# A change to a kernel

A Trainium2 kernel in raw Bass. Each change is traced through the code before it is run; then its result is given, and at the end why.

## The inputs

The reference program's inputs, by name, type and shape:

~~~text
L0_attn_x: float32 [2, 2048, 256]
L0_attn_norm_w: float32 [256]
L0_attn_in_proj_w: float32 [1024, 256]
L0_attn_conv_w: float32 [512, 4]
L0_attn_conv_b: float32 [512]
L0_attn_x_proj_w: float32 [48, 512]
L0_attn_dt_proj_w: float32 [512, 16]
L0_attn_dt_proj_b: float32 [512]
L0_attn_A_log: float32 [512, 16]
L0_attn_D: float32 [512]
L0_attn_out_proj_w: float32 [256, 512]
L0_ffn_w1_w: float32 [1024, 256]
L0_ffn_w1_s: float32 [1024]
L0_ffn_w2_w: float32 [1024, 256]
L0_ffn_w2_s: float32 [1024]
L0_ffn_h1_w: float32 [1024, 1024]
L0_ffn_h1_s: float32 [1024]
L0_ffn_h2_w: float32 [1024, 1024]
L0_ffn_h2_s: float32 [1024]
L0_ffn_w3_w: float32 [256, 1024]
L0_ffn_w3_s: float32 [256]
~~~

## The kernel

This version passes the check below. Parts that the changes do not touch are left out, as marked.

~~~python
from contextlib import ExitStack
import concourse.bass as bass
from concourse import mybir
ALU = mybir.AluOpType
ACT = mybir.ActivationFunctionType
AX = mybir.AxisListType
F32 = mybir.dt.float32
F32R = mybir.dt.float32r
I32 = mybir.dt.int32
P = 128
T = 256
TT = T // P
# ... lines 13 to 15 left out
class Steps:
    def __init__(self, sem, names):
        self.sem, self.names = sem, list(names)
        self.per_chunk = len(self.names)
    def at(self, chunk, name):
        return chunk * self.per_chunk + (2 * self.per_chunk + self.names.index(name) + 1)
    def piece(self, chunk, index):
        return chunk * (16 * self.per_chunk) + index * 16 + (2 * self.per_chunk + 1) * 16
def build(nc, x, in_proj, x_proj, dt_proj, out_proj, w1, w2, h1, h2, w3, cols, w3_s, out):
    B, L, DM = x.shape
    R, DI = dt_proj.shape
    N = (x_proj.shape[1] - R) // 2
# ... lines 28 to 30 left out
    CHUNKS = B * L // T
    PER_SEQ = L // T
    assert B == 2 and PER_SEQ % 2 == 0 and N % 2 == 0 and (DT, KM, HM, TT) == (4, 2, 8, 2) and DM == T
    at, col_at = 0, {}
# ... lines 35 to 39 left out
    x_in = x.rearrange("b (c t p) d -> (b c) p t d", t=TT, p=P)
    x_out = out.rearrange("b (c t p) d -> (b c) p t d", t=TT, p=P)
    ctx = ExitStack()
    with ctx:
# ... lines 44 to 47 left out
        def sem(name):
            return ctx.enter_context(nc.semaphore(name))
# ... lines 50 to 66 left out
        xh = sb("xh", [P, TT, DM])
# ... lines 68 to 77 left out
        hn = e_sp[:, 0:2, :]
        hT = e_sp[:, 2:4, :]
        dtx = xdbl[AT_DT:AT_DT + R, :]
        all_stats = sb("stats", [P, 3, TT, 6])
        hstat, tstat, fstat = (all_stats[:, i, :, :] for i in range(3))
        moments = sb("moments", [P, 3, TT, 2])
        hmv, tmv, fmv = (moments[:, i, :, :] for i in range(3))
# ... lines 85 to 119 left out
        END_PIECES = LAYER_PIECES + TT * HM
        dA = [pb(f"dA{i}", [P, 2, T]) for i in range(2)]
        sT = [pb(f"sT{i}", [P, DI]) for i in range(TT)]
        hP = [pb(f"hP{i}", [P, 2, T]) for i in range(2)]
        fP = [pb(f"fP{i}", [P, 2, T]) for i in range(2)]
# ... lines 125 to 132 stand in the diff
        acc_vec = Steps(sem("acc_vec"), [f"y{t}_{n}" for n in range(N) for t in range(TT)])
        tail_vec = Steps(sem("tail_vec"),
                         ["y_d0", "y_d1", "yz0", "yz1", "o_add", "o_stats", "o_aggr", "x_stats", "x_aggr", "xf_lo"] + [f"b{m}" for i in B_ORDER for m in (2 * i, 2 * i + 1)])
        end_vec = Steps(sem("end_vec"),
                        ["stats", "aggr"])
        head_act = Steps(sem("head_act"),
                         ["hn", "hT", "halo", "u0", "u1", "cbase", "silu0", "silu1",
                          "zs", "dtx", "ct", "v0", "v1", "e", "l", "first_decay"])
        decay_act = Steps(sem("decay_act"), [f"{k}{n}" for n in range(N) for k in ("e01_", "e23_")])
        carry_act = Steps(sem("carry_act"), [f"h{n}" for n in range(N)])
        tail_act = Steps(sem("tail_act"),
# ... lines 144 to 146 left out
        end_act = Steps(sem("end_act"), [f"h2_{m}" for m in range(HM - 1)]
                        + ["gelu2_0", f"h2_{HM - 1}", "gelu2_1", "hi2_0", "hi2_1", "w3", "norm"])
        head_pe = Steps(sem("head_pe"), ["hT", "z0", "z1", "u0", "u1", "xp", "cT", "d0", "d1"])
        turn_pe = Steps(sem("turn_pe"), [f"t{t}_{n}" for n in range(N) for t in range(TT)])
        tail_pe = Steps(sem("tail_pe"),
                        ["yT0", "yT1", "out", "xfT"] + [f"a{i}" for i in range(HM // 2)] + [f"b{i}" for i in B_ORDER]
                        + [f"h1_{m}" for m in range(HM)])
        end_pe = Steps(sem("end_pe"), [f"h2_{m}" for m in range(HM)] + ["w3"])
        head_pool = Steps(sem("head_pool"), ["first_rate", "X"])
        ROOT = ["minus", "w", "h", "g", "s", "sw", "n", "r", "nmr"]
        head_ln = Steps(sem("head_ln"), ["minus", "w1", "v", "w", "h", "g", "s", "sw", "n", "r", "nmr", "mr"])
        tail_ln = Steps(sem("tail_ln"), [f"{s}_{k}" for s in "ox" for k in ROOT])
        end_ln = Steps(sem("end_ln"), ROOT)
        carry_pool = Steps(sem("carry_pool"), ["low", "high"])
        scan_pool = Steps(sem("scan_pool"), [f"{k}{n}" for n in range(N) for k in ("product", "dBu")])
        tail_pool = Steps(sem("tail_pool"), ["x1", "lo0_1", "lo0_0"])
        end_pool = Steps(sem("end_pool"), ["lo1_0", "lo1_1", "lo2_0", "lo2_1", "out", "sum"])
        xh_in = Steps(sem("xh_in"), ["dma"] * 15 + ["landed"])
        xt_in = Steps(sem("xt_in"), ["dma"] * 15 + ["landed"])
        b_stored = Steps(sem("b_stored"), ["dma"] * 15 + ["landed"])
        b_in = [Steps(sem(f"b_in{i}"), range(LOADS // 2)) for i in range(2)]
        out_stored = Steps(sem("out_stored"), ["dma"] * 15 + ["landed"])
        tail_piece_in = Steps(sem("tail_piece_in"), range(TAIL_PIECES))
        tail_piece_used = Steps(sem("tail_piece_used"), range(TAIL_PIECES))
        end_piece_in = Steps(sem("end_piece_in"), range(END_PIECES))
        end_piece_used = Steps(sem("end_piece_used"), range(END_PIECES))
        M = range(HM)
        last_pe = Steps(sem("last_pe"),
# ... lines 175 to 177 left out
        last_act = Steps(sem("last_act"),
# ... lines 179 to 184 left out
        last_vec = Steps(sem("last_vec"),
                         ["y_d0", "y_d1", "yz0", "yz1", "e1_lo6", "e1_lo7", "o_add", "o_stats", "o_aggr", "e2_lo0",
                          "x1", "x_stats", "x_aggr"] + [f"e2_lo{m}" for m in range(1, 7)] + ["xf_lo", "e2_lo7", "ab_p0"]
# ... lines 188 to 191 left out
        last_pool = Steps(sem("last_pool"), ["e1_lo_low", "e1_lo_mid"])
        last_ln = Steps(sem("last_ln"), [f"{s}_{k}" for s in "oxef" for k in ROOT])
        last_stored = sem("last_stored")
        first_vec = Steps(sem("first_vec"),
                          ["x_stats", "x_aggr"] + [f"tap{q}_{k}" for q in range(2) for k in range(CONV - 1)]
                          + ["sum0", "res0", "sum1", "res1", "delta0", "X0", "delta1", "X1"])
        first_act = Steps(sem("first_act"),
                          ["hn", "halo", "hT", "u0", "base0", "u1", "base1", "silu0", "zs0", "silu1", "zs1",
                           "dtx", "v0", "e0", "v1", "e1", "ct", "l0", "l1"])
        first_pe = Steps(sem("first_pe"), ["hT", "u0", "u1", "z0", "z1", "xp", "d0", "d1", "cT"])
# ... lines 202 to 231 left out
        def start(eng, *steps):
            for s in steps:
                eng.sem_inc(s.sem, 2 * s.per_chunk)
        def iterate(engine, body):
            body(0, 0, 0, scan=True, head=True)
            body(1, 1, 1, scan=True, head=True, tail=True)
            for c in range(2, CHUNKS - 1):
                body(c, c % 2, c % 3, scan=True, head=True, tail=True, end=True,
# ... lines 240 to 245 stand in the diff
            return (n + third) % 3
        def slot_before(c, n):
            return (c, n - 3) if n >= 3 else (c - 1, n - 3 + N)
        USES = (["yT0", "yT1", "out"] + [f"h2_{m}" for m in range(HM)] + ["xfT", "w3"] + [f"a{i}" for i in range(HM // 2)]
                + [f"b{i}" for i in B_ORDER] + [f"h1_{m}" for m in range(HM)])
        def ring(par, use):
            return fP[(par + USES.index(use)) % 2]
        def last_reader(c, use, tail=True, end=True):
            def reader(c, name):
                if name[:2] == "yT":
                    return tail_vec, c - 1, f"yz{name[2]}"
                if name == "out":
                    return tail_vec, c - 1, "o_add"
                if name == "xfT":
                    return tail_vec, c - 1, "xf_lo"
# ... lines 261 to 266 left out
                return (tail_act if name[0] == "a" else tail_vec), c - 1, f"{name[0]}{2 * int(name[1:]) + 1}"
            assert len(USES) % 2 == 1
            at = USES.index(use) - 2
            while at >= 0:
                of_end = USES[at] == "w3" or USES[at].startswith("h2")
                if end if of_end else tail:
# ... lines 273 to 275 left out
        LAST = CHUNKS - 1
        def is_last(f):
            return isinstance(f, int) and f == LAST - 1
# ... lines 279 to 303 left out
        def _(sp):
            start(sp, xh_in, xt_in, out_stored, tail_piece_in, end_piece_in)
            sp.sem_inc(tail_piece_in.sem, 30 * TAIL_PIECES)
            sp.sem_inc(end_piece_in.sem, 30 * END_PIECES)
            sp.dma_start(xh[:, :, :], x_in[0]).then_inc(xh_in.sem, 16)
# ... lines 309 to 329 left out
            sp.wait_ge(first_act.sem, first_act.at(0, "hn"))
            sp.dma_start(xh[:, :, :], x_in[1]).then_inc(xh_in.sem, 16)
# ... lines 332 to 341 left out
            def body(c, par, third, scan=False, head=False, tail=False, end=False, prepare=False,
                     seq_start=None, head_seq_start=None):
                if isinstance(c, int) and c == 1:
                    sp.wait_ge(flag_set, 2)
                    some_lo[0] = sp.value_load(some_inexact[0:1, 0:1], min_val=0, max_val=1)
                if end:
                    with sp.If(some_lo[0] != 0):
# ... lines 349 to 352 left out
                                sp.dma_start(piece, tiles_of(h2)[m, q]).then_inc(end_piece_in.sem, 16)
                        for t in range(TT):
                            with sp.Fori(0, HM) as k:
                                sp.wait_ge(end_piece_used.sem,
                                           end_piece_used.at(c - 2, 0) - 1 + LAYER_PIECES + t * HM + k)
                                sp.dma_start(w_piece[:, :], w3.rearrange("(k p) n -> k p n", p=P)[k])\
# ... lines 359 to 364 stand in the diff
                            sp.wait_ge(end_piece_used.sem, end_piece_used.at(c - 2, END_PIECES - 1))
                            sp.wait_ge(tail_piece_used.sem, tail_piece_used.at(c - 1, 0) - 1 + m)
                            sp.dma_start(piece, tiles_of(w1)[m, 0]).then_inc(tail_piece_in.sem, 16)
                        for half in (1, 0):
                            for m in range(HM // 2):
                                sp.wait_ge(tail_piece_used.sem,
# ... lines 371 to 374 left out
                                sp.wait_ge(tail_piece_used.sem,
                                           tail_piece_used.at(c - 1, 2 * HM) - 1 + q + m * pairs)
                                sp.dma_start(piece, tiles_of(h1)[m, q]).then_inc(tail_piece_in.sem, 16)
                    with sp.Else():
                        sp.nop()
# ... lines 380 to 388 stand in the diff
            iterate(sp, body)
            def stream_end(g):
                with sp.Fori(0, HM) as m:
                    for q in range(pairs):
                        sp.wait_ge(tail_piece_used.sem, tail_piece_used.at(g, TAIL_PIECES - 1))
# ... lines 394 to 419 left out
            sp.wait_ge(out_stored.sem, out_stored.at(LAST - 2, "landed"))
            sp.wait_ge(last_stored, 16 * (1 + TT))
        @block.gpsimd
        def _(pool):
# ... lines 424 to 473 left out
            def carry_in(c, half, first):
                rows = slice(half * N // 2, (half + 1) * N // 2)
                def clear():
                    pool.wait_ge(head_act.sem, head_act.at(c, "first_decay"))
# ... lines 478 to 481 left out
                def decayed():
                    pool.wait_ge(head_act.sem, head_act.at(c, "first_decay"))
# ... lines 484 to 487 left out
                if isinstance(first, bool):
# ... lines 489 to 498 left out
            def head_factors(h):
                    w, g, s, m = hsm[:, 4:6, :], hsm[:, 6:8, :], hsm[:, 8:10, :], hsm[:, 10, :]
                    rows = hsm[:, 0:4, :].rearrange("p (a b) t -> p a b t", b=2)
                    pool.tensor_tensor(m, hmv[:, :, 0], minus_one, ALU.mult).then_inc(head_ln.sem, 1)
                    pool.tensor_tensor(w[:, 0, :], hmv[:, :, 1], ln_eps, ALU.add).then_inc(head_ln.sem, 1)
                    pool.tensor_tensor(w[:, 1, :], hmv[:, :, 1], both_scale, ALU.mult).then_inc(head_ln.sem, 1)
                    pool.wait_ge(head_ln.sem, head_ln.at(h, "v"))
                    pool.tensor_tensor(w[:, 1, :], w[:, 1, :], both_eps, ALU.add).then_inc(head_ln.sem, 1)
                    root(head_ln, h, ["w", "h", "g", "s", "sw", "n", "r"], w, g, s, rows[:, :, 0, :])
# ... lines 508 to 516 stand in the diff
                    pool.tensor_tensor(mr[hp][:, :, :], hsm[:, 0:2, :],
                                       zeros[:, 0:2 * TT].rearrange("p (a t) -> p a t", t=TT),
                                       ALU.add).then_inc(head_ln.sem, 1)
                if hs == 28:
                    pool.wait_ge(head_vec.sem, head_vec.at(h, "delta"))
                    pool.wait_ge(carry_pool.sem, carry_pool.at(h - 1, "high"))
# ... lines 523 to 534 left out
            def tail_step(f, fp, hs):
                if hs in (5, 8):
                    s, row = ("o", 0) if hs == 5 else ("x", 6)
                    pool.wait_ge(tail_vec.sem, tail_vec.at(f, f"{s}_aggr"))
                    normal(tail_ln, f, f"{s}_", tmv, tsm, row)
                if hs == 7:
                    pool.wait_ge(tail_act.sem, tail_act.at(f, "o_norm"))
                    pool.wait_ge(out_stored.sem, out_stored.at(f - 2, "landed"))
                    pool.tensor_tensor(x1[fp][:, :, :], xt[:, :, :], o[:, :, :], ALU.add).then_inc(tail_pool.sem, 1)
                if hs == 20:
                    low_part(tail_act, f, "hi0_1", 1).then_inc(tail_pool.sem, 1)
                if hs == 22:
                    low_part(tail_act, f, "hi0_0", 0).then_inc(tail_pool.sem, 1)
            def end_step(g, gp, hs):
# ... lines 549 to 551 left out
                    low_part(end_act, g, f"hi2_{hs - 12}", hs - 12).then_inc(end_pool.sem, 1)
                if hs == 16:
                    pool.wait_ge(end_act.sem, end_act.at(g, "w3"))
                    pool.wait_ge(late_in, 16 * LATE)
                    pool.tensor_tensor(o[:, :, :], o[:, :, :], s_3[:, None, :].broadcast_to([P, TT, DM]),
                                       ALU.mult).then_inc(end_pool.sem, 1)
# ... lines 558 to 564 stand in the diff
                     seq_start=None, head_seq_start=None):
                for hs in range(HALVES):
                    n = hs // 2
                    if scan and hs == 9 and not (isinstance(c, int) and c == 0):
                        carry_in(c, 1, False if seq_start is None else seq_start)
                    if end and hs == 13:
                        end_step(c - 2, par, hs)
                    if tail and hs in (5, 7):
# ... lines 573 to 578 stand in the diff
                        tail_step(c - 1, 1 - par, hs)
                    if head:
                        head_step(c + 1, 1 - par, hs, prepare if head_seq_start is None else head_seq_start)
                    if head and hs >= HALVES - 2:
                        front(c + 1, 1 - par, (third + 1) % 3, hs - (HALVES - 2))
            def wait_first(steps, name):
                pool.wait_ge(steps.sem, steps.at(0, name))
            wait_first(first_vec, "x_aggr")
            head_factors(0)
# ... lines 588 to 599 left out
            for q in range(2):
                wait_first(first_vec, f"X{q}")
# ... lines 602 to 608 left out
            pool.sem_inc(head_pool.sem, head_pool.per_chunk)
            front(0, 0, 0, 1)
            iterate(pool, body)
            for name, rows, dst, free in (("low", slice(0, 4), last_set[0][:, :, :], (tail_vec, "yz1")),
# ... lines 613 to 619 left out
            pool.wait_ge(last_vec.sem, last_vec.at(0, "x_aggr"))
# ... lines 621 to 624 left out
            normal(last_ln, 0, "f_", hmv, hsm, 0)
        @block.tensor
        def _(pe):
# ... lines 628 to 634 left out
            def split_products(dst, w, cols_, hi, lo, ks, used, landed, chunk, piece, second=None):
# ... lines 636 to 638 left out
                for j, i in enumerate(ks if piece is None else range(len(ks))):
# ... lines 640 to 644 left out
                    else:
                        if i % 2 == 0:
                            pe.wait_ge(landed.sem, landed.piece(chunk, piece + i // 2))
# ... lines 648 to 656 left out
            def turn(c, third, n, t):
                if t == 0:
                    pe.wait_ge(scan_vec.sem, scan_vec.at(c, f"d23_{n}"))
                if n > 0:
                    pe.wait_ge(acc_vec.sem, acc_vec.at(c, f"y{t}_{n - 1}"))
                else:
                    pe.wait_ge(acc_vec.sem, acc_vec.at(c - 1, f"y{t}_{N - 1}"))
# ... lines 664 to 675 left out
            def head_step(h, hp, hs):
                if hs == 8:
                    pe.wait_ge(head_act.sem, head_act.at(h, "hn"))
                    pe.wait_ge(head_vec.sem, head_vec.at(h - 1, "delta"))
                    for k in range(KM):
                        for t in range(TT):
                            mm = pe.transpose(hP[0][:, k, t * P:(t + 1) * P], hn[:, t, k * P:(k + 1) * P],
                                              ident[:, :])
                    mm.then_inc(head_pe.sem, 1)
                if 10 <= hs < 14:
                    q = hs - 10
                    if q == 0:
                        pe.wait_ge(head_act.sem, head_act.at(h, "hT"))
                    elif q >= 2:
                        pe.wait_ge(head_vec.sem, head_vec.at(h, ("z0", "z1")[q - 2]))
# ... lines 691 to 695 left out
                if hs == 20:
                    pe.wait_ge(head_act.sem, head_act.at(h, "silu1"))
                    products(hP[1][0:XC, 0, :], lambda k: w_x[:, k, :], lambda k: uc[hp][:, k, :],
                             DT).then_inc(head_pe.sem, 1)
                if hs == 22:
                    pe.wait_ge(head_act.sem, head_act.at(h, "dtx"))
# ... lines 702 to 705 left out
                    for q in range(2):
                        if q == 1:
                            pe.wait_ge(head_act.sem, head_act.at(h, "ct"))
# ... lines 709 to 717 left out
            def branch(f, fp, which, i, stream):
                name = f"{'ab'[which]}{i}"
                if name == "a0":
                    pe.wait_ge(tail_vec.sem, tail_vec.at(f, "xf_lo"))
                steps, chunk, reader = last_reader(f + 1, name)
                pe.wait_ge(steps.sem, steps.at(chunk, reader))
                for t in range(2):
                    m = 2 * i + t
                    mm = split_products(ring(1 - fp, name)[:, t, :], (w_1, w_2)[which], slice(m * P, (m + 1) * P),
                                        xfT_hi, xfT_lo, range(KM), tail_piece_used, tail_piece_in, f,
                                        HM * which + 2 * (B_ORDER.index(i) if which else i) + t if stream else None)
# ... lines 729 to 758 left out
            def hidden2(g, gp, m, stream, tail):
# ... lines 760 to 763 left out
                steps, chunk, name = last_reader(g + 2, f"h2_{m}", tail=tail)
# ... lines 765 to 768 left out
            def last_product(g, gp, stream, tail):
                pe.wait_ge(end_pool.sem, end_pool.at(g, "lo2_0"))
                steps, chunk, name = last_reader(g + 2, "w3", tail=tail)
# ... lines 772 to 790 left out
            def tail_step(f, fp, hs):
                if hs == 2:
                    for i in range(2):
                        steps, chunk, name = last_reader(f + 1, f"yT{i}")
                        pe.wait_ge(steps.sem, steps.at(chunk, name))
                        for t in range(TT):
                            pe.wait_ge(acc_vec.sem, acc_vec.at(f, f"y{t}_{N - 1}"))
# ... lines 798 to 801 left out
                if hs == 3:
                    pe.wait_ge(tail_vec.sem, tail_vec.at(f, "yz1"))
# ... lines 804 to 818 left out
                parts = {15: (0, (0, 1)), 16: (0, (2, 3)), 17: (1, B_ORDER[:2]), 20: (1, B_ORDER[2:])}
# ... lines 820 to 840 left out
            def end_step(g, gp, hs, tail):
                if 3 <= hs < 11:
                    with pe.If(some_lo[0] != 0):
                        hidden2(g, gp, hs - 3, True, tail)
                    with pe.Else():
                        hidden2(g, gp, hs - 3, False, tail)
                if hs == 14:
                    with pe.If(some_lo[0] != 0):
                        last_product(g, gp, True, tail)
                    with pe.Else():
                        last_product(g, gp, False, tail)
            def body(c, par, third, scan=False, head=False, tail=False, end=False, prepare=False,
                     seq_start=None, head_seq_start=None):
                for hs in range(HALVES):
# ... lines 855 to 857 left out
                    if tail and n == 0:
                        turn(c - 1, (third + 2) % 3, N - 1, hs % 2)
                    if tail and hs == 3:
                        tail_step(c - 1, 1 - par, hs)
                    if end:
                        end_step(c - 2, par, hs, tail)
                    if tail and hs != 3:
                        tail_step(c - 1, 1 - par, hs)
                    if head:
# ... lines 867 to 869 left out
                    if isinstance(c, int) and c == 1 and hs == 0:
# ... lines 871 to 877 left out
            wait_first("hn")
            for k in range(KM):
                for t in range(TT):
                    mm = pe.transpose(hP[0][:, k, t * P:(t + 1) * P], hn[:, t, k * P:(k + 1) * P], ident[:, :])
# ... lines 882 to 911 left out
            pe.sem_inc(head_pe.sem, head_pe.per_chunk)
# ... lines 913 to 920 left out
            def streamed(dst, ks, second, used, landed, chunk, piece):
                for k in range(ks):
                    if k % 2 == 0:
                        pe.wait_ge(landed.sem, landed.piece(chunk, piece + k // 2))
# ... lines 925 to 933 left out
            def layer_tile(name, w, m, second, ready, used, landed, chunk, piece):
                dst = last_bank(name)[:, 0, :]
                wait_last(*last_free(name))
                def stream():
# ... lines 938 to 940 left out
                    streamed(dst, HM, second, used, landed, chunk, piece).then_inc(last_pe.sem, 1)
# ... lines 942 to 995 left out
            for i in range(2):
                pe.wait_ge(head_vec.sem, head_vec.at(LAST, "delta"))
                for t in range(TT):
                    pe.wait_ge(acc_vec.sem, acc_vec.at(LAST, f"y{t}_{N - 1}"))
# ... lines 1000 to 1036 left out
        def _(act):
            start(act, first_act, last_act, head_act, decay_act, carry_act, tail_act, end_act, b_stored, b_in[0], b_in[1])
            for landed in b_in:
                act.sem_inc(landed.sem, 30 * (LOADS // 2))
# ... lines 1041 to 1052 left out
            def staging_free(h, buf):
                if isinstance(h, int) and h == 1:
                    act.wait_ge(stage_marked, max(s for s in range(S_COUNT) if STAGE_BUF[s] == buf) + 1)
            def front(c, par, n, half):
# ... lines 1057 to 1059 left out
                if n >= 1:
                    act.wait_ge(scan_vec.sem, scan_vec.at(c, f"{read}{n - 1}"))
                else:
                    act.wait_ge(scan_vec.sem, scan_vec.at(c - 1, f"{read}{N - 1}"))
# ... lines 1064 to 1068 left out
            def keep(c, third, n):
                act.wait_ge(scan_vec.sem, scan_vec.at(c, f"d23_{n}"))
                act.copy(carry[:, n, :], S[slot(third, n)][:, :, T - 1]).then_inc(carry_act.sem, 1)
            def store_B(h, hp):
                act.wait_ge(head_act.sem, head_act.at(h, "dtx"))
                for landed in b_in:
                    act.wait_ge(landed.sem, landed.piece(h - 2, LOADS // 2 - 1))
                act.dma_start(b_rows[hp, :].rearrange("(n t) -> n t", n=N), xdbl[0:N, :]).then_inc(b_stored.sem, 16)
            def load_B(h, hp, q):
                if q == 0:
                    act.wait_ge(b_stored.sem, b_stored.at(h, "landed"))
# ... lines 1080 to 1092 left out
            def halo(h, first):
                ahead, last = u_ext[:, :, 0:CONV - 1], u_ext[:, :, T:T + CONV - 1]
                def clear():
                    act.wait_ge(carry_clear, 2)
                    act.wait_ge(head_vec.sem, head_vec.at(h - 1, "tap2"))
                    act.copy(ahead, zeros[:, :, None].broadcast_to([P, DT, CONV - 1])).then_inc(head_act.sem, 1)
                def shift():
                    act.wait_ge(head_vec.sem, head_vec.at(h - 1, "tap2"))
                    act.copy(ahead, last).then_inc(head_act.sem, 1)
                if isinstance(first, bool):
# ... lines 1103 to 1111 left out
            def head_step(h, hp, hs, first):
                if hs == 6:
                    act.wait_ge(head_ln.sem, head_ln.at(h, "nmr"))
                    normed(hn, xh, hsm, 2).then_inc(head_act.sem, 1)
                if hs == 9:
# ... lines 1117 to 1119 left out
                    a.then_inc(head_act.sem, 1)
                if hs == 10:
                    halo(h, first)
                if hs in (13, 14):
                    q = hs - 13
                    act.wait_ge(head_pe.sem, head_pe.at(h, f"u{q}"))
                    act.copy(u_ext[:, 2 * q:2 * q + 2, CONV - 1:], hP[(q + 1) % 2][:, :, :]).then_inc(head_act.sem, 1)
                if hs == 14:
                    act.wait_ge(head_act.sem, head_act.at(h, "u1"))
# ... lines 1129 to 1132 left out
                    a.then_inc(head_act.sem, 1)
                if hs == 21:
                    act.wait_ge(head_pe.sem, head_pe.at(h, "xp"))
                    act.wait_ge(head_pe.sem, head_pe.at(h - 1, "cT"))
                    act.wait_ge(b_stored.sem, b_stored.at(h - 1, "landed"))
                    act.copy(xdbl[:, :], hP[1][0:XC, 0, :]).then_inc(head_act.sem, 1)
                if hs == 22:
                    store_B(h, hp)
                if hs == 22:
                    act.wait_ge(head_pe.sem, head_pe.at(h, "cT"))
                    act.wait_ge(acc_vec.sem, acc_vec.at(h - 2, f"y{TT - 1}_{N - 1}"))
                    act.copy(CT[hp][:, :, :], hP[1][:, 1, 0:TT * XC].rearrange("p (t n) -> p t n", t=TT)[:, :, AT_C:XC])\
                       .then_inc(head_act.sem, 1)
                if hs in (23, 24):
# ... lines 1147 to 1154 left out
                    a.then_inc(head_act.sem, 1)
                if hs == 24:
                    act.wait_ge(head_act.sem, head_act.at(h, "v1"))
                    for q in range(2):
                        a = act.activation(hP[q][:, :, :], hP[q][:, :, :], ACT.Exp, scale=-1.0)
                    a.then_inc(head_act.sem, 1)
                if hs in (25, 29):
                    load_B(h, hp, (hs - 25) // 4)
                if hs == 28:
                    act.wait_ge(head_pool.sem, head_pool.at(h, "first_rate"))
                    act.activation(first_decay[:, :, :], first_decay[:, :, :], ACT.Exp).then_inc(head_act.sem, 1)
                if hs == 26:
                    act.wait_ge(head_vec.sem, head_vec.at(h, "res"))
                    for q in range(2):
                        a = act.activation(hP[q][:, :, :], hP[q][:, :, :], ACT.Ln, bias=1.0)
                    a.then_inc(head_act.sem, 1)
            def silus(h, hp, f, fp, head, tail):
                if tail:
# ... lines 1173 to 1176 left out
                if head:
                    act.wait_ge(head_vec.sem, head_vec.at(h, "tap2"))
                    staging_free(h, 3)
                    for q in range(2):
                        act.activation(uc[hp][:, 2 * q:2 * q + 2, :], hP[(q + 1) % 2][:, :, :],
                                       ACT.Silu).then_inc(head_act.sem, 1)
                    act.wait_ge(head_vec.sem, head_vec.at(h, "z1"))
                    act.activation(z[hp][:, :, :], z[hp][:, :, :], ACT.Silu).then_inc(head_act.sem, 1)
                act.preload_act_table_set(LN_EXP)
            def tail_step(f, fp, hs):
                if hs == 2:
                    act.wait_ge(xt_in.sem, xt_in.at(f, "landed"))
                    act.wait_ge(end_pool.sem, end_pool.at(f - 2, "sum"))
                    normed(o, xt, mr[fp], 0).then_inc(tail_act.sem, 1)
                if hs == 6:
                    act.wait_ge(tail_ln.sem, tail_ln.at(f, "o_nmr"))
                    normed(o, o, tsm, 0).then_inc(tail_act.sem, 1)
                if hs == 10:
                    act.wait_ge(tail_ln.sem, tail_ln.at(f, "x_nmr"))
                    normed(o, x1[fp], tsm, 6).then_inc(tail_act.sem, 1)
                if hs == 14:
                    act.wait_ge(tail_pe.sem, tail_pe.at(f, "xfT"))
                    act.copy(xfT_hi, ring(1 - fp, "xfT")[:, :, :]).then_inc(tail_act.sem, 1)
                if hs in (16, 17):
                    if hs == 16:
                        act.wait_ge(end_pool.sem, end_pool.at(f - 1, "lo2_1"))
                    for i in (2 * hs - 32, 2 * hs - 31):
                        act.wait_ge(tail_pe.sem, tail_pe.at(f, f"a{i}"))
                        for t in range(2):
# ... lines 1206 to 1215 stand in the diff
                if 25 <= hs < (31 if is_last(f) else 32):
                    m = hs - 25
                    if m == 0:
                        act.wait_ge(tail_pool.sem, tail_pool.at(f, "lo0_0"))
                    scaled(f, tail_act, tail_pe, f"h1_{m}", m, ring(1 - fp, f"h1_{m}"), c_("h1_s", m))
                if hs == 31 and not is_last(f):
                    m = HM - 1
                    gelu(f, tail_act, f"h1_{HM // 2 - 1}", 0)
                    scaled(f, tail_act, tail_pe, f"h1_{m}", m, ring(1 - fp, f"h1_{m}"), c_("h1_s", m))
                    round_half(f, tail_act, "gelu1_0", 0)
                    gelu(f, tail_act, f"h1_{m}", 1)
                    act.preload_act_table_set(LN_EXP)
# ... lines 1228 to 1259 left out
            def body(c, par, third, scan=False, head=False, tail=False, end=False, prepare=False,
                     seq_start=None, head_seq_start=None):
                for hs in range(HALVES):
                    n = hs // 2
                    if head and hs == 24:
                        head_step(c + 1, 1 - par, hs, prepare if head_seq_start is None else head_seq_start)
                    if scan and hs % 2 == 0 and n > 0:
                        keep(c, third, n - 1)
                    if tail and hs == 0:
                        keep(c - 1, (third + 2) % 3, N - 1)
                    if scan and n + 1 < N:
# ... lines 1271 to 1279 stand in the diff
                    if tail and hs == 22:
                        tail_step(c - 1, 1 - par, hs)
                    if scan and hs % 4 == 1 and hs < 24:
                        load_B(c, par, 2 + hs // 4)
                    if hs == 18:
                        silus(c + 1, 1 - par, c - 1, 1 - par, head, tail)
# ... lines 1286 to 1291 left out
            act.wait_ge(xh_in.sem, xh_in.at(0, "landed"))
            act.wait_ge(head_ln.sem, head_ln.at(0, "nmr"))
            normed(hn, xh, hsm, 2).then_inc(first_act.sem, 1)
# ... lines 1295 to 1313 left out
            for q in range(2):
                wait_first(first_vec, f"tap{q}_{CONV - 2}")
# ... lines 1316 to 1339 left out
            for q in range(2):
                wait_first(first_vec, f"res{q}")
# ... lines 1342 to 1345 left out
            act.sem_inc(head_act.sem, head_act.per_chunk)
            for half in range(2):
                wait_first(first_vec, f"delta{half}")
# ... lines 1349 to 1365 left out
            act.wait_ge(xt_in.sem, xt_in.at(LAST, "landed"))
# ... lines 1367 to 1399 left out
            act.preload_act_table_set("gelu_and_others")
            for i, scale in ((1, "h1_s"), (2, "h2_s")):
                wait_last(last_vec, "ab_lo7" if i == 1 else "f1_lo7")
                for m in range(HM):
                    gelu_tile((last_pe.sem, last_pe.at(0, f"f{i}_{m}")), f"f{i}", m,
                              last_bank(f"f{i}_{m}")[:, 0, :], c_(scale, m), i == 2)
        @block.vector
        def _(dve):
            start(dve, first_vec, last_vec, head_vec, scan_vec, acc_vec, tail_vec, end_vec)
            for half in range(2):
                dve.memset(dA[half][:, :, :], 0.0).then_inc(gaps_zero, 1)
            dve.wait_ge(cols_in, 16)
            def mark_stage(s):
                w, src, k = STAGES[s]
                n = SC // src.shape[1]
                on_pool = s in ON_POOL
                dve.wait_ge(stage_hi[on_pool], sum((i in ON_POOL) == on_pool for i in range(s + 1)))
# ... lines 1417 to 1421 left out
            def stats(steps, c, names, src, stat, mv):
                for t in range(TT):
                    a = dve.bn_stats(stat[:, t, :], src[:, t, :])
                a.then_inc(steps.sem, 1)
                dve.wait_ge(steps.sem, steps.at(c, names[0]))
                dve.memset(gate[:, :], 0.0)
                for t in range(TT):
                    a = dve.bn_aggr(mv[:, t, :], stat[:, t, :])
                a.then_inc(steps.sem, 1)
            def back(c, third, n, half):
# ... lines 1432 to 1438 left out
                a.then_inc(scan_vec.sem, 1)
            def gather(c, par, n, t):
                dve.wait_ge(turn_pe.sem, turn_pe.at(c, f"t{t}_{n}"))
                y, w = acc[:, t, :], CT[par][:, t, n:n + 1]
                if n == 0:
                    dve.wait_ge(head_act.sem, head_act.at(c, "ct"))
                    dve.wait_ge(tail_pe.sem, tail_pe.at(c - 1, "yT1"))
                    a = dve.tensor_scalar(y, sT[t][:, :], w, None, ALU.mult)
                else:
                    dve.wait_ge(acc_vec.sem, acc_vec.at(c, f"y{t}_{n - 1}"))
# ... lines 1449 to 1457 stand in the diff
                    dve.wait_ge(tail_pe.sem, tail_pe.at(h - 2, "out"))
                    for q in range(2):
                        dve.wait_ge(head_pe.sem, head_pe.at(h, f"z{q}"))
                        dve.tensor_scalar(z[hp][:, 2 * q:2 * q + 2, :], hP[(q + 1) % 2][:, :, :], 1.0, None,
                                          ALU.mult).then_inc(head_vec.sem, 1)
                if hs in (15, 16, 17):
                    k = hs - 15
                    if k == 0:
                        dve.wait_ge(head_act.sem, head_act.at(h, "cbase"))
                    else:
                        dve.wait_ge(head_vec.sem, head_vec.at(h, f"tap{k - 1}"))
# ... lines 1469 to 1472 left out
                    a.then_inc(head_vec.sem, 1)
                if hs == 25:
                    dve.wait_ge(head_act.sem, head_act.at(h, "e"))
# ... lines 1476 to 1479 left out
                    a.then_inc(head_vec.sem, 1)
                    dve.wait_ge(head_vec.sem, head_vec.at(h, "sum"))
# ... lines 1482 to 1485 left out
                    a.then_inc(head_vec.sem, 1)
                if hs == 27:
                    dve.wait_ge(head_act.sem, head_act.at(h, "l"))
# ... lines 1489 to 1491 left out
                    a.then_inc(head_vec.sem, 1)
            def split_input(f, fp):
                dve.wait_ge(tail_act.sem, tail_act.at(f, "xf_hi"))
                dve.tensor_tensor(xfT_lo, ring(1 - fp, "xfT")[:, :, :], xfT_hi.bitcast(F32),
                                  ALU.subtract).then_inc(tail_vec.sem, 1)
            def tail_step(f, fp, hs, head):
                if hs == 1:
                    for i in range(2):
                        dve.wait_ge(tail_pe.sem, tail_pe.at(f, f"yT{i}"))
                        for d in (2 * i, 2 * i + 1):
                            y = ring(1 - fp, f"yT{i}")[:, d % 2, :]
                            a = dve.scalar_tensor_tensor(y, uc[fp][:, d, :], c_("D", d), y, ALU.mult, ALU.add)
                        a.then_inc(tail_vec.sem, 1)
                    for i in range(2):
                        dve.wait_ge(tail_vec.sem, tail_vec.at(f, f"y_d{i}"))
                        dve.tensor_tensor(z[fp][:, 2 * i:2 * i + 2, :], ring(1 - fp, f"yT{i}")[:, :, :],
                                          z[fp][:, 2 * i:2 * i + 2, :], ALU.mult).then_inc(tail_vec.sem, 1)
                if hs == 4:
                    dve.wait_ge(tail_act.sem, tail_act.at(f, "o_base"))
# ... lines 1511 to 1524 stand in the diff
                            m = 2 * i + t
                            dve.scalar_tensor_tensor(Rw[:, m, :], ring(1 - fp, f"b{i}")[:, t, :], c_("w2_s", m),
                                                     Rw[:, m, :], ALU.mult, ALU.mult).then_inc(tail_vec.sem, 1)
            def end_step(g, gp, hs):
                if hs == 17:
                    dve.wait_ge(end_pool.sem, end_pool.at(g, "out"))
                    stats(end_vec, g, ("stats", "aggr"), o, fstat, fmv)
            def body(c, par, third, scan=False, head=False, tail=False, end=False, prepare=False,
                     seq_start=None, head_seq_start=None):
                for hs in range(HALVES):
# ... lines 1535 to 1537 left out
                    if hs % 2 == 0:
                        if scan and n >= 2:
                            gather(c, par, n - 2, 1)
                        if tail and n == 0:
                            gather(c - 1, 1 - par, N - 2, 1)
                    else:
                        if scan and n >= 1:
                            gather(c, par, n - 1, 0)
# ... lines 1546 to 1551 stand in the diff
                        end_step(c - 2, par, hs)
                    if tail:
                        tail_step(c - 1, 1 - par, hs, head)
                    if head:
                        head_step(c + 1, 1 - par, hs)
                    for s in stages_at(c, hs, MARK_AT):
                        mark_stage(s)
                    if isinstance(c, int) and c == 0 and hs == HALVES - 1:
# ... lines 1560 to 1566 left out
            dve.wait_ge(xh_in.sem, xh_in.at(0, "landed"))
            stats(first_vec, 0, ("x_stats", "x_aggr"), xh, hstat, hmv)
            for s in range(3):
                mark_stage(s)
            for q in range(2):
                for k in range(CONV - 1):
                    if k == 0:
                        wait_first(first_act, f"base{q}")
                    else:
                        wait_first(first_vec, f"tap{q}_{k - 1}")
# ... lines 1577 to 1581 left out
                    a.then_inc(first_vec.sem, 1)
            for s in range(3, 7):
                mark_stage(s)
            for q in range(2):
                pair = slice(2 * q, 2 * q + 2)
                wait_first(first_act, f"e{q}")
                dve.scalar_tensor_tensor(X[0][:, pair, :], hP[q][:, :, :], 1.0, delta[0][:, pair, :],
                                         ALU.add, ALU.subtract).then_inc(first_vec.sem, 1)
                wait_first(first_vec, f"sum{q}")
                dve.scalar_tensor_tensor(X[0][:, pair, :], X[0][:, pair, :], -1.0, hP[q][:, :, :],
                                         ALU.add, ALU.subtract).then_inc(first_vec.sem, 1)
            for q in range(2):
                pair = slice(2 * q, 2 * q + 2)
                wait_first(first_act, f"l{q}")
                dve.tensor_tensor(delta[0][:, pair, :], hP[q][:, :, :], X[0][:, pair, :],
                                  ALU.subtract).then_inc(first_vec.sem, 1)
                wait_first(first_vec, f"delta{q}")
                dve.tensor_tensor(X[0][:, pair, :], delta[0][:, pair, :], uc[0][:, pair, :],
                                  ALU.mult).then_inc(first_vec.sem, 1)
# ... lines 1601 to 1606 stand in the diff
                dve.wait_ge(steps.sem, steps.at(0, name))
            def low_tile(layer, m, second):
                wait_last(last_act, f"{layer}_h{m}")
                dve.tensor_tensor(last_lo(second, m), Rw[:, m, :], last_hi(second, m).bitcast(F32),
                                  ALU.subtract).then_inc(last_vec.sem, 1)
            def scaled_out(dst, banks, name):
# ... lines 1613 to 1637 left out
            stats(last_vec, 0, ("o_stats", "o_aggr"), o, tstat, tmv)
            low_tile("e2", 0, False)
            wait_last(last_act, "o_norm")
            dve.wait_ge(out_stored.sem, out_stored.at(LAST - 2, "landed"))
            dve.tensor_tensor(x1[1][:, :, :], xt[:, :, :], o[:, :, :], ALU.add).then_inc(last_vec.sem, 1)
            wait_last(last_vec, "x1")
            stats(last_vec, 0, ("x_stats", "x_aggr"), x1[1], tstat, tmv)
# ... lines 1645 to 1662 left out
            stats(last_vec, 0, ("e_stats", "e_aggr"), e_out, fstat, fmv)
# ... lines 1664 to 1678 left out
            stats(last_vec, 0, ("f_stats", "f_aggr"), f_out, hstat, hmv)
# ... lines 1680 to 1714 left out
~~~

## The check

Each version is built for the chip and then run in the instruction-level simulator with its race detector on. The run must end, and the outputs must be finite and agree with the reference within bounds. A version can fail by a data race, a semaphore race, a deadlock, NaN or inf, wrong values, a read of memory that it has not written, or a refusal by the build. The simulator fills memory that was never written with NaN and refuses most reads of bytes that still belong to an earlier tile. The race detector takes semaphore waits and drains, with what follows from them, as order. Queue order serves between TensorE's matmuls and transposes, except in the row-tile case below; on another engine it does not order a compute instruction's write after an earlier compute instruction's read, whatever the distance. It also counts as data races, when nothing orders them, two engines on one PSUM bank and 32-partition quadrant, reads included; two matmuls from different row tiles of one tiling mode into one bank and quadrant; and two Pool instructions in which different Q7 cores both read or both write the same 16 partitions, the cores being counted from each operand's start partition. A wait on an engine's compute instruction covers its earlier compute instructions. Most reads of SBUF or PSUM bytes last written under another tensor's name are refused, padding included.

## Change 1, to the kernel above

~~~diff
--- before.py
+++ after.py
@@ -125,8 +125,9 @@
         def c_(name, i, n=1):
             return col[:, col_at[name] + i:col_at[name] + i + n]
         B_ORDER = [(i + HM // 4) % (HM // 2) for i in range(HM // 2)]
+        ahead_vec = Steps(sem("ahead_vec"), ["x_stats", "x_aggr"])
         head_vec = Steps(sem("head_vec"),
-                         ["x_stats", "x_aggr", "z0", "z1", "tap0", "tap1", "tap2",
+                         ["z0", "z1", "tap0", "tap1", "tap2",
                           "sum", "res", "delta"])
         scan_vec = Steps(sem("scan_vec"),
                          [f"{k}{n}" for n in range(N) for k in ("d01_", "d23_")])
@@ -240,6 +241,8 @@
                      seq_start=(c % PER_SEQ == 0), head_seq_start=((c + 1) % PER_SEQ == 0))
             body(CHUNKS - 1, 1, (CHUNKS - 1) % 3, scan=True, tail=True, end=True)
         HALVES = 2 * N
+        def rows_ahead(c, hs, late):
+            return ([c + 1] if c < 2 and hs == 3 else []) + ([c + 2] if 1 <= c < CHUNKS - 2 and hs == late else [])
         def stages_at(c, hs, table):
             return table.get(hs, ()) if isinstance(c, int) and c == 0 else ()
         def slot(third, n):
@@ -359,6 +362,9 @@
                                   .then_inc(end_piece_in.sem, 16)
                     with sp.Else():
                         sp.nop()
+                if head and c + 2 < CHUNKS:
+                    sp.wait_ge(head_act.sem, head_act.at(c + 1, "hn"))
+                    sp.dma_start(xh[:, :, :], x_in[c + 2]).then_inc(xh_in.sem, 16)
                 if tail:
                     with sp.If(some_lo[0] != 0):
                         with sp.Fori(0, HM) as m:
@@ -380,9 +386,6 @@
                 if end:
                     sp.wait_ge(end_pool.sem, end_pool.at(c - 2, "sum"))
                     sp.dma_start(x_out[c - 2], x1[par][:, :, :]).then_inc(out_stored.sem, 16)
-                if head and not (isinstance(c, int) and c + 2 >= CHUNKS):
-                    sp.wait_ge(head_act.sem, head_act.at(c + 1, "hn"))
-                    sp.dma_start(xh[:, :, :], x_in[c + 2]).then_inc(xh_in.sem, 16)
                 if scan:
                     sp.wait_ge(tail_pool.sem, tail_pool.at(c - 1, "x1"))
                     sp.dma_start(xt[:, :, :], x_in[c]).then_inc(xt_in.sem, 16)
@@ -508,9 +511,6 @@
                     pool.tensor_tensor(rows[:, :, 1, :], m[:, None, :].broadcast_to([P, 2, TT]), rows[:, :, 0, :],
                                        ALU.mult).then_inc(head_ln.sem, 1)
             def head_step(h, hp, hs, first):
-                if hs == 3:
-                    pool.wait_ge(head_vec.sem, head_vec.at(h, "x_aggr"))
-                    head_factors(h)
                 if hs == 4:
                     pool.wait_ge(head_ln.sem, head_ln.at(h, "nmr"))
                     pool.wait_ge(tail_act.sem, tail_act.at(h - 2, "o_base"))
@@ -558,7 +558,7 @@
                 if hs == 18:
                     pool.wait_ge(end_vec.sem, end_vec.at(g, "aggr"))
                     normal(end_ln, g, "", fmv, fsm, 0)
-                if hs == 20:
+                if hs == 21:
                     pool.wait_ge(end_act.sem, end_act.at(g, "norm"))
                     pool.tensor_tensor(x1[gp][:, :, :], x1[gp][:, :, :], o[:, :, :], ALU.add).then_inc(end_pool.sem, 1)
             def body(c, par, third, scan=False, head=False, tail=False, end=False, prepare=False,
@@ -573,6 +573,9 @@
                         tail_step(c - 1, 1 - par, hs)
                     if scan and hs % 2 == 1 and n + 2 < N:
                         front(c, par, third, n + 2)
+                    for h in rows_ahead(c, hs, 20):
+                        pool.wait_ge(ahead_vec.sem, ahead_vec.at(h, "x_aggr"))
+                        head_factors(h)
                     if end and hs != 13:
                         end_step(c - 2, par, hs)
                     if tail and hs not in (5, 7):
@@ -1206,10 +1209,10 @@
                             m = 2 * i + t
                             act.activation(Rw[:, m, :], ring(1 - fp, f"a{i}")[:, t, :], ACT.Copy,
                                            scale=c_("w1_s", m)).then_inc(tail_act.sem, 1)
-                if hs in (20, 22):
-                    half = 1 if hs == 20 else 0
+                if hs in (19, 22):
+                    half = 1 if hs == 19 else 0
                     rows = slice(half * HM // 2, (half + 1) * HM // 2)
-                    if hs == 20:
+                    if hs == 19:
                         act.wait_ge(end_pe.sem, end_pe.at(f - 1, "w3"))
                     act.wait_ge(tail_vec.sem, tail_vec.at(f, f"b{(half + 1) * HM // 2 - 1}"))
                     act.copy(Ghi[:, rows, :], Rw[:, rows, :]).then_inc(tail_act.sem, 1)
@@ -1271,9 +1274,11 @@
                         front(c, par, n + 1, hs % 2)
                     if head and hs >= HALVES - 2:
                         front(c + 1, 1 - par, 0, hs % 2)
+                    if tail and hs == 19:
+                        tail_step(c - 1, 1 - par, hs)
                     if end:
                         end_step(c - 2, par, hs)
-                    if tail and hs != 22:
+                    if tail and hs not in (19, 22):
                         tail_step(c - 1, 1 - par, hs)
                     if head and hs != 24:
                         head_step(c + 1, 1 - par, hs, prepare if head_seq_start is None else head_seq_start)
@@ -1449,9 +1454,6 @@
                     a = dve.scalar_tensor_tensor(y, sT[t][:, :], w, y, ALU.mult, ALU.add)
                 a.then_inc(acc_vec.sem, 1)
             def head_step(h, hp, hs):
-                if hs == 3:
-                    dve.wait_ge(xh_in.sem, xh_in.at(h, "landed"))
-                    stats(head_vec, h, ("x_stats", "x_aggr"), xh, hstat, hmv)
                 if hs == 12:
                     if h == 1:
                         dve.wait_ge(stage_marked, max(s for s in range(S_COUNT) if STAGE_BUF[s] == 6) + 1)
@@ -1511,14 +1513,13 @@
                     dve.wait_ge(tail_pe.sem, tail_pe.at(f, "out"))
                     dve.tensor_tensor(o[:, :, :], ring(1 - fp, "out")[:, :, :], o[:, :, :],
                                       ALU.add).then_inc(tail_vec.sem, 1)
-                if hs == 5:
                     dve.wait_ge(tail_vec.sem, tail_vec.at(f, "o_add"))
                     stats(tail_vec, f, ("o_stats", "o_aggr"), o, tstat, tmv)
                 if hs == 8:
                     dve.wait_ge(tail_pool.sem, tail_pool.at(f, "x1"))
                     stats(tail_vec, f, ("x_stats", "x_aggr"), x1[fp], tstat, tmv)
-                if hs in (19, 21):
-                    for i in B_ORDER[hs - 19:hs - 17]:
+                if hs in (19, 20, 21):
+                    for i in {19: B_ORDER[:2], 20: B_ORDER[2:3], 21: B_ORDER[3:]}[hs]:
                         dve.wait_ge(tail_act.sem, tail_act.at(f, f"silu{2 * i // (HM // 2)}"))
                         dve.wait_ge(tail_pe.sem, tail_pe.at(f, f"b{i}"))
                         for t in range(2):
@@ -1546,6 +1547,9 @@
                         if tail and n == 0:
                             gather(c - 1, 1 - par, N - 1, 0)
                             gather(c - 1, 1 - par, N - 1, 1)
+                    for h in rows_ahead(c, hs, 13):
+                        dve.wait_ge(xh_in.sem, xh_in.at(h, "landed"))
+                        stats(ahead_vec, h, ("x_stats", "x_aggr"), xh, hstat, hmv)
                     if tail and hs == 15:
                         split_input(c - 1, 1 - par)
                     if end:
@@ -1601,6 +1605,7 @@
             for s in range(7, FIRST_BODY):
                 mark_stage(s)
             wait_first(first_vec, "X1")
+            dve.sem_inc(ahead_vec.sem, ahead_vec.per_chunk)
             dve.sem_inc(head_vec.sem, head_vec.per_chunk)
             iterate(dve, body)
             def wait_last(steps, name):
~~~

### Trace

1. Hunks in order.
- Semaphores: new `ahead_vec` Steps with two names. `head_vec` drops from 10 names to 8.
- New `rows_ahead(c, hs, late)` chooses which chunk's row statistics are made in a half-step.
- SP: the `xh` load of chunk c+2 moves ahead of the tail streams.
- Pool: `head_factors(h)` (buffers `hsm`, `hmv`, semaphore `head_ln`) leaves `head_step` for `body`, at hs 3 or 20. The end step's final add moves from hs 20 to 21.
- ACT: the first `Ghi` copy moves from hs 20 to 19, issued before `end_step`.
- DVE: the `xh` statistics leave `head_step` and increment `ahead_vec` at hs 3 or 13. The `o` statistics go from hs 5 to 4. The `b` products spread over hs 19, 20, 21.
- DVE prologue: `dve.sem_inc(ahead_vec.sem, ahead_vec.per_chunk)` is added.

2. What does `rows_ahead` produce?
- c=0: hs 3 gives [1].
- c=1: hs 3 gives [2], and the late point gives [3] if 1 < CHUNKS-2.
- c=2: the late point gives [4] while c < CHUNKS-2.
- c=CHUNKS-3: gives CHUNKS-1. c=CHUNKS-2: nothing.

Chunks 1 to CHUNKS-1 are each done once, in rising order, and chunk 0 is done in the prologue. The coverage is complete, and `c` is a Python int in every trip of `iterate`.

3. Semaphore arithmetic of `head_vec`. There are 8 names. `start` adds 16 and the prologue adds 8, which makes 24. For h=1, `at(1, "z0")` = 8 + 16 + 0 + 1 = 25, the value after the first increment. The names left are z0, z1, tap0..2, sum, res and delta, which are the ones `head_step` increments. All printed readers use only these names. This count agrees.

4. Semaphore arithmetic of `ahead_vec`. It has 2 names, so `at(chunk, name)` = 2*chunk + 4 + index + 1. The 4 is the bias `2 * self.per_chunk`. Who adds that bias? For every other Steps object it comes from `start`, whose body is `eng.sem_inc(s.sem, 2 * s.per_chunk)`. The DVE line reads `start(dve, first_vec, last_vec, head_vec, scan_vec, acc_vec, tail_vec, end_vec)`. No hunk touches this line, and `ahead_vec` is not in it.

5. Could another line supply the 4? `Steps.__init__` stores the semaphore and names and increments nothing. The added lines naming `ahead_vec` are its definition, Pool's wait, DVE's `stats` call and the one `sem_inc` by `per_chunk`, which is 2. Lines left out are unchanged from a version without this name, so none of them can name it. The printed `start` calls on SP and ACT list their own objects explicitly. The value before `iterate(dve, body)` is therefore 0 + 2 = 2, not 6.

6. Running DVE in body 0, hs 3, h=1:
- `dve.wait_ge(xh_in.sem, xh_in.at(1, "landed"))`. SP issues `x_in[1]` after `first_act.at(0, "hn")`, in its prologue, so this passes.
- `stats(ahead_vec, 1, ("x_stats", "x_aggr"), xh, hstat, hmv)` runs two `bn_stats`, and the second increments: 2 becomes 3.
- Inside `stats`: `dve.wait_ge(steps.sem, steps.at(c, names[0]))` with at(1, "x_stats") = 2 + 4 + 0 + 1 = 7.

The semaphore is 3. Its only incrementer is DVE itself, and the next increment (`bn_aggr`) stands behind this wait. DVE stops for ever.

7. Do the other engines release it? Pool in body 0, hs 3 waits `ahead_vec.at(1, "x_aggr")` = 8, which never comes. ACT then never gets `head_ln.at(1, "nmr")`, so `head_act.at(1, "hn")` does not arrive. SP's moved wait asks for that same value, so it could not be met either. Nothing outside DVE writes `ahead_vec`. The stall closes on every schedule.

8. Can a race come before this point? Before hs 3 of body 0 the changed text only alters semaphore numbers. The access to `xh`, `hstat` and `hmv` for h=1 lies in the same half-step as before, behind the same landed wait. The `Ghi`, `o` and `b` moves need `tail`, so c >= 1, and are never reached.

9. The remaining places, taken as if the bias were right.
- Reuse of `hsm` at c=1, hs 20 for h=3: `x_aggr` of 3 follows the landing of `xh` 3, which follows `hn` of 2, so ACT's read of `hsm` is finished. Pool's own `mr` read of chunk 2 is covered by `head_ln.at(3, "v")`, a cumulative count met before `rows` is rewritten.
- `hmv` rewritten at hs 13: `hn` of 2 came after `nmr` of 2, so Pool's reads are over.
- The `o` statistics at hs 4 keep the wait on `o_add`.
- `b` order: hs 19 gives B_ORDER[:2] = 2, 3; hs 20 gives 0; hs 21 gives 1. The increments keep the order of `tail_vec`. ACT's hs 19 copy waits `b3`, which is DVE work of hs 19 whose inputs PE issues at hs 17. No cycle shows there in the printed lines.
- Pool's add at hs 21 falls after `lo0_1` at hs 20. These are separate semaphores, and each has its own order unchanged.

10. Build rules: no new operand kind or memory is introduced, and one more semaphore is small against the 256 on the core, of which some are reserved. The build can lower a wait for 7 like any other, so a refusal is unlikely, unless the build itself reports the stall.

11. Weighing. The single fault found is certain: `ahead_vec` is read with a bias of 4 that no line adds, and DVE waits for 7 while the semaphore stands at 3, in the first body. It comes ahead of every reordered access. The forecast is a hang.

Verdict before the run: it deadlocks (chance of passing: 3 in 100).

### Result

The version deadlocked.

~~~text
DeadlockException: Deadlock detected!
simulate(): machine quiescent with 36 timeline(s) still parked — deadlock:
  core 0 I-104: parked on SemWait { wait: SyncWait { sync_type: semaphore, id: 157, ant_name: Some("stage_marked"), wait_mode: sem_ge_imm, wait_value: Some(13), wait_reg: None }, receive_overhead_ns: 0 }
  core 0 I-26441: parked on SemWait { wait: SyncWait { sync_type: semaphore, id: 102, ant_name: Some("scan_vec"), wait_mode: sem_ge_imm, wait_value: Some(69), wait_reg: None }, receive_overhead_ns: 8 }
  core 0 I-2812: parked on SemWait { wait: SyncWait { sync_type: semaphore, id: 100, ant_name: Some("ahead_vec"), wait_mode: sem_ge_imm, wait_value: Some(8), wait_reg: None }, receive_overhead_ns: 35 }
[cut]
~~~

## Trying a fix

Steps 4 to 6 of the trace found this fault. The message's `ahead_vec` wait for 8 is Pool's wait for `x_aggr` of chunk 1 from step 7; DVE's own wait for 7 would stand in the cut part. The repair adds `ahead_vec` to DVE's `start` call, which supplies the missing 4.

~~~diff
--- before.py
+++ after.py
@@ -1411,5 +1411,5 @@
         @block.vector
         def _(dve):
-            start(dve, first_vec, last_vec, head_vec, scan_vec, acc_vec, tail_vec, end_vec)
+            start(dve, first_vec, last_vec, ahead_vec, head_vec, scan_vec, acc_vec, tail_vec, end_vec)
             for half in range(2):
                 dve.memset(dA[half][:, :, :], 0.0).then_inc(gaps_zero, 1)
~~~

The bias of 4 and the prologue's 2 make 6, so `x_stats` of chunk 1 gives 7 and `x_aggr` gives 8, as the waits ask. The new risk is what the stall hid: the earlier `xh` load, statistics at hs 13, factors at hs 20, and the moved `Ghi`, `o` and `b` work now run for the first time. The printed waits seem to order them, but left-out readers of `hsm` or the rings could still race or stall. Chance of passing: 83 in 100.

The patched version passed the check.

The pass confirms that the start offset was the missing piece and that no other fault shows in the simulator; the patched version was not run on a chip. The patch cures the fault: the semaphore now holds what its waits assume, with no order beyond what the change intended. It gives up no overlap and no part of the change, and the printed code shows no other place to mend.

## Why change 1 failed

The deciding rule comes from the code: the offset `2 * self.per_chunk` in `Steps.at` must be matched by an increment, in this kernel the one in `start`. Before the change the row statistics were counted on `head_vec`, which stands in DVE's `start` list, so its waits could be met. The same wait would stall the kernel on a chip as well (not run): the Trainium skill's page on debugging hangs lists unsatisfiable semaphore waits as a cause of kernel hangs.

The trace in hindsight. The forecast was right. Steps 4 to 6 decided it, and step 7 gave the value that the message shows for Pool.

Step 9 has one false detail: "ACT's hs 19 copy waits `b3`". With `half` = 1 and HM = 8 the code gives `b{(half + 1) * HM // 2 - 1}` = `b7`. `b7` comes from product tile 3, done at half-step 19; `b3` is made at 21.

Step 4's "every other Steps object" rests partly on left-out lines, since the `start` calls of Pool and the Tensor engine are not printed. The deadlock says nothing about the moves examined in step 9; the pass of the patched version settles them for the simulator, as a whole and not one by one.

To carry over. When a change adds a counted semaphore whose wait values carry a built-in offset, evaluate the first wait by hand and check that every increment it counts on is issued, here the offset from the `start` list and chunk 0's share from the prologue `sem_inc`.
